# Typed pass: weighting and the aggregation matmuls moved to the start of each block, with index preparation two blocks ahead and the `oh` targets one block ahead

A Trainium2 kernel in raw Bass, reviewed for correctness before it was run.

## The reference

~~~python
import numpy as np
import jax
import jax.numpy as jnp
def _softmax(x, axis=-1):
    return jax.nn.softmax(x, axis=axis)
def _gelu(x):
    return jax.nn.gelu(x, approximate=True)
def _silu(x):
    return jax.nn.silu(x)
def _sigmoid(x):
    return jax.nn.sigmoid(x)
def _layernorm(x, axis=-1, eps=1e-05):
    m = jnp.mean(x, axis=axis, keepdims=True)
    v = jnp.var(x, axis=axis, keepdims=True)
    return (x - m) / jnp.sqrt(v + eps)
def _scatter_add(tgt, idx, src, axis=0):
    return tgt.at[idx].add(src)
def _segment_sum(src, seg, n):
    return jax.ops.segment_sum(src, seg, n)
kernel_name = 'mk_gnn_resnorm_d4_gnn_r8_47b7a5'
def setup_inputs(seed: int=0):
    np.random.seed(seed)
    _w = jnp.asarray
    def _rec_inputs():
        import jax
        import jax.numpy as jnp
        _gk = jax.random.key(seed)
        x = -0.0005121 + 1.001 * jax.random.normal(jax.random.fold_in(_gk, 1), (12500, 64), jnp.float32)
        _s = jax.random.randint(jax.random.fold_in(_gk, 2), (200000,), 0, 12500, jnp.int32)
        _d = jax.random.randint(jax.random.fold_in(_gk, 3), (200000,), 0, 12500, jnp.int32)
        _loop = jnp.arange(12500, dtype=jnp.int32)
        src = jnp.concatenate([_s, _d, _loop])
        dst = jnp.concatenate([_d, _s, _loop])
        _o = jnp.argsort(dst, stable=True)
        src = src[_o]
        dst = dst[_o]
        edge_attr_32 = 0.000216709 + 1.00012 * jax.random.normal(jax.random.fold_in(_gk, 12), (412500, 32), jnp.float32)
        edge_type_64 = jax.random.randint(jax.random.fold_in(_gk, 14), (412500,), 0, 64, jnp.int32)
        edge_weight1 = jax.random.uniform(jax.random.fold_in(_gk, 15), (412500, 1), jnp.float32, 0.0, 0.999998)
        return (x, src, dst, edge_attr_32, edge_type_64, edge_weight1)
    x, src, dst, edge_attr_32, edge_type_64, edge_weight1 = _rec_inputs()
    def _L0_gnn_setup():
        import jax, jax.numpy as jnp
        import numpy as np
        N_NODES = 6250
        N_EDGES = 200000
        IN_F = 64
        OUT_F = 64
        NUM_RELS = 64
        NUM_BASES = 64
        BN_EPS = 1e-05
        key = jax.random.key(seed)
        ks = jax.random.split(key, 12)
        node_feats = jax.random.normal(ks[0], (N_NODES, IN_F), dtype=jnp.float32)
        src = jax.random.randint(ks[1], (N_EDGES,), 0, N_NODES, dtype=jnp.int32)
        dst = jax.random.randint(ks[2], (N_EDGES,), 0, N_NODES, dtype=jnp.int32)
        etype = jax.random.randint(ks[3], (N_EDGES,), 0, NUM_RELS, dtype=jnp.int32)
        norm = jax.random.uniform(ks[4], (N_EDGES, 1), dtype=jnp.float32)
        basis = jax.random.normal(ks[5], (NUM_BASES, IN_F, OUT_F), dtype=jnp.float32) * (1.0 / np.sqrt(IN_F))
        comp = jax.random.normal(ks[6], (NUM_RELS, NUM_BASES), dtype=jnp.float32) * (1.0 / np.sqrt(NUM_BASES))
        bias = jnp.zeros((OUT_F,), dtype=jnp.float32)
        res_w = jax.random.normal(ks[7], (OUT_F, IN_F), dtype=jnp.float32) * (1.0 / np.sqrt(IN_F))
        res_b = jnp.zeros((OUT_F,), dtype=jnp.float32)
        gamma = jnp.ones((OUT_F,), dtype=jnp.float32)
        beta = jnp.zeros((OUT_F,), dtype=jnp.float32)
        return {'node_feats': node_feats, 'src': src, 'dst': dst, 'etype': etype, 'norm': norm, 'basis': basis, 'comp': comp, 'bias': bias, 'res_w': res_w, 'res_b': res_b, 'gamma': gamma, 'beta': beta}
    _L0_gnn_all = _L0_gnn_setup()
    _L0_gnn_in = {k: v for k, v in _L0_gnn_all.items() if k in ('basis', 'comp', 'bias', 'res_w', 'res_b', 'gamma', 'beta')}
    del _L0_gnn_all
    def _L1_gnn_setup():
        import jax, jax.numpy as jnp
        import numpy as np
        from jax.ops import segment_sum
        N_NODES = 12500
        N_EDGES = 200000
        IN_CH, HIDDEN, OUT_CH = (64, 128, 64)
        def _gcn_prep(edge_index, n_nodes):
            loops = jnp.arange(n_nodes, dtype=edge_index.dtype)
            src = jnp.concatenate([edge_index[0], loops])
            dst = jnp.concatenate([edge_index[1], loops])
            deg = segment_sum(jnp.ones_like(dst, dtype=jnp.float32), dst, num_segments=n_nodes)
            dinv = jax.lax.rsqrt(jnp.maximum(deg, 1.0))
            norm = dinv[src] * dinv[dst]
            return (src, dst, norm)
        def _gcn_conv(h, W, b, src, dst, norm, n_nodes):
            m = h @ W
            agg = segment_sum(m[src] * norm[:, None], dst, num_segments=n_nodes)
            return agg + b
        key = jax.random.key(seed)
        ks = jax.random.split(key, 6)
        x = jax.random.normal(ks[0], (N_NODES, IN_CH), dtype=jnp.float32)
        edge_index = jax.random.randint(ks[1], (2, N_EDGES), 0, N_NODES, dtype=jnp.int32)
        W1 = jax.random.normal(ks[2], (IN_CH, HIDDEN), dtype=jnp.float32) * (1.0 / np.sqrt(IN_CH))
        b1 = jnp.zeros((HIDDEN,), dtype=jnp.float32)
        W2 = jax.random.normal(ks[3], (HIDDEN, OUT_CH), dtype=jnp.float32) * (1.0 / np.sqrt(HIDDEN))
        b2 = jnp.zeros((OUT_CH,), dtype=jnp.float32)
        return {'x': x, 'edge_index': edge_index, 'W1': W1, 'b1': b1, 'W2': W2, 'b2': b2}
    _L1_gnn_all = _L1_gnn_setup()
    _L1_gnn_in = {k: v for k, v in _L1_gnn_all.items() if k in ('W1', 'b1', 'W2', 'b2')}
    del _L1_gnn_all
    def _L2_gnn_setup():
        import jax, jax.numpy as jnp
        import numpy as np
        N_NODES = 6250
        N_EDGES = 100000
        D_NODE = 64
        D_EDGE = 32
        D_HID = 128
        def _mlp(x, W1, b1, W2, b2):
            return jax.nn.relu(x @ W1 + b1) @ W2 + b2
        key = jax.random.key(seed)
        ks = jax.random.split(key, 12)
        inp = {'nodes': jax.random.normal(ks[0], (N_NODES, D_NODE), dtype=jnp.float32), 'row': jax.random.randint(ks[1], (N_EDGES,), 0, N_NODES, dtype=jnp.int32), 'col': jax.random.randint(ks[2], (N_EDGES,), 0, N_NODES, dtype=jnp.int32), 'edge_features': jax.random.normal(ks[3], (N_EDGES, D_EDGE), dtype=jnp.float32)}
        d_in_msg = 2 * D_NODE + D_EDGE
        inp['mW1'] = jax.random.normal(ks[4], (d_in_msg, D_HID), dtype=jnp.float32) / np.sqrt(d_in_msg)
        inp['mb1'] = jnp.zeros((D_HID,), dtype=jnp.float32)
        inp['mW2'] = jax.random.normal(ks[5], (D_HID, D_NODE), dtype=jnp.float32) / np.sqrt(D_HID)
        inp['mb2'] = jnp.zeros((D_NODE,), dtype=jnp.float32)
        d_in_upd = 2 * D_NODE
        inp['uW1'] = jax.random.normal(ks[6], (d_in_upd, D_HID), dtype=jnp.float32) / np.sqrt(d_in_upd)
        inp['ub1'] = jnp.zeros((D_HID,), dtype=jnp.float32)
        inp['uW2'] = jax.random.normal(ks[7], (D_HID, D_NODE), dtype=jnp.float32) / np.sqrt(D_HID)
        inp['ub2'] = jnp.zeros((D_NODE,), dtype=jnp.float32)
        return inp
    _L2_gnn_all = _L2_gnn_setup()
    _L2_gnn_in = {k: v for k, v in _L2_gnn_all.items() if k in ('mW1', 'mb1', 'mW2', 'mb2', 'uW1', 'ub1', 'uW2', 'ub2')}
    del _L2_gnn_all
    def _L3_gnn_setup():
        import jax, jax.numpy as jnp
        import numpy as np
        N_NODES = 12500
        key = jax.random.key(seed)
        k1, k2 = jax.random.split(key)
        x = jax.random.normal(k1, (N_NODES, 64), dtype=jnp.float32)
        edge_index = jax.random.randint(k2, (2, 156250), 0, N_NODES, dtype=jnp.int64)
        return {'x': x, 'edge_index': edge_index}
    _L3_gnn_all = _L3_gnn_setup()
    _L3_gnn_in = {k: v for k, v in _L3_gnn_all.items() if k in ()}
    del _L3_gnn_all
    return {'x': x, 'src': src, 'dst': dst, 'edge_attr_32': edge_attr_32, 'edge_type_64': edge_type_64, 'edge_weight1': edge_weight1, 'L0_gnn_basis': _L0_gnn_in['basis'], 'L0_gnn_comp': _L0_gnn_in['comp'], 'L0_gnn_bias': _L0_gnn_in['bias'], 'L0_gnn_res_w': _L0_gnn_in['res_w'], 'L0_gnn_res_b': _L0_gnn_in['res_b'], 'L0_gnn_gamma': _L0_gnn_in['gamma'], 'L0_gnn_beta': _L0_gnn_in['beta'], 'L1_gnn_W1': _L1_gnn_in['W1'], 'L1_gnn_b1': _L1_gnn_in['b1'], 'L1_gnn_W2': _L1_gnn_in['W2'], 'L1_gnn_b2': _L1_gnn_in['b2'], 'L2_gnn_mW1': _L2_gnn_in['mW1'], 'L2_gnn_mb1': _L2_gnn_in['mb1'], 'L2_gnn_mW2': _L2_gnn_in['mW2'], 'L2_gnn_mb2': _L2_gnn_in['mb2'], 'L2_gnn_uW1': _L2_gnn_in['uW1'], 'L2_gnn_ub1': _L2_gnn_in['ub1'], 'L2_gnn_uW2': _L2_gnn_in['uW2'], 'L2_gnn_ub2': _L2_gnn_in['ub2']}
def reference(x, src, dst, edge_attr_32, edge_type_64, edge_weight1, L0_gnn_basis, L0_gnn_comp, L0_gnn_bias, L0_gnn_res_w, L0_gnn_res_b, L0_gnn_gamma, L0_gnn_beta, L1_gnn_W1, L1_gnn_b1, L1_gnn_W2, L1_gnn_b2, L2_gnn_mW1, L2_gnn_mb1, L2_gnn_mW2, L2_gnn_mb2, L2_gnn_uW1, L2_gnn_ub1, L2_gnn_uW2, L2_gnn_ub2):
    import jax
    import jax.numpy as jnp
    def _L0_gnn_ref(node_feats, src, dst, etype, norm, basis, comp, bias, res_w, res_b, gamma, beta):
        import jax, jax.numpy as jnp
        import numpy as np
        N_NODES = 6250
        N_EDGES = 200000
        IN_F = 64
        OUT_F = 64
        NUM_RELS = 64
        NUM_BASES = 64
        BN_EPS = 1e-05
        N = node_feats.shape[0]
        R = comp.shape[0]
        W = jnp.einsum('rb,bio->rio', comp, basis)
        msg = node_feats[src] * norm
        seg = etype.astype(jnp.int32) * N + dst
        s = jax.ops.segment_sum(msg, seg, num_segments=R * N)
        s = s.reshape(R, N, -1)
        h = jnp.einsum('rni,rio->no', s, W) + bias
        h = jax.nn.relu(h)
        res = jax.nn.relu(node_feats @ res_w.T + res_b)
        y = h + res
        mean = jnp.mean(y, axis=0)
        var = jnp.var(y, axis=0)
        return (y - mean) * jax.lax.rsqrt(var + BN_EPS) * gamma + beta
    def _L1_gnn_ref(x, edge_index, W1, b1, W2, b2):
        import jax, jax.numpy as jnp
        import numpy as np
        from jax.ops import segment_sum
        N_NODES = 12500
        N_EDGES = 200000
        IN_CH, HIDDEN, OUT_CH = (64, 128, 64)
        def _gcn_prep(edge_index, n_nodes):
            loops = jnp.arange(n_nodes, dtype=edge_index.dtype)
            src = jnp.concatenate([edge_index[0], loops])
            dst = jnp.concatenate([edge_index[1], loops])
            deg = segment_sum(jnp.ones_like(dst, dtype=jnp.float32), dst, num_segments=n_nodes)
            dinv = jax.lax.rsqrt(jnp.maximum(deg, 1.0))
            norm = dinv[src] * dinv[dst]
            return (src, dst, norm)
        def _gcn_conv(h, W, b, src, dst, norm, n_nodes):
            m = h @ W
            agg = segment_sum(m[src] * norm[:, None], dst, num_segments=n_nodes)
            return agg + b
        n = x.shape[0]
        src, dst, norm = _gcn_prep(edge_index, n)
        h1 = jax.nn.relu(_gcn_conv(x, W1, b1, src, dst, norm, n))
        h2 = _gcn_conv(h1, W2, b2, src, dst, norm, n)
        return h2
    def _L2_gnn_ref(nodes, row, col, edge_features, mW1, mb1, mW2, mb2, uW1, ub1, uW2, ub2):
        import jax, jax.numpy as jnp
        import numpy as np
        N_NODES = 6250
        N_EDGES = 100000
        D_NODE = 64
        D_EDGE = 32
        D_HID = 128
        def _mlp(x, W1, b1, W2, b2):
            return jax.nn.relu(x @ W1 + b1) @ W2 + b2
        msg_in = jnp.concatenate([nodes[row], nodes[col], edge_features], axis=-1)
        messages = _mlp(msg_in, mW1, mb1, mW2, mb2)
        aggregated = jax.ops.segment_sum(messages, col, num_segments=nodes.shape[0])
        upd_in = jnp.concatenate([nodes, aggregated], axis=-1)
        return _mlp(upd_in, uW1, ub1, uW2, ub2)
    def _L3_gnn_ref(x, edge_index):
        import jax, jax.numpy as jnp
        import numpy as np
        N_NODES = 12500
        col = edge_index[1]
        messages = x[col]
        out = jax.ops.segment_sum(messages, col, num_segments=x.shape[0])
        return out
    edge_index = jnp.stack([src, dst])
    x = _layernorm(x + _L0_gnn_ref(x, src, dst, edge_type_64, edge_weight1, L0_gnn_basis, L0_gnn_comp, L0_gnn_bias, L0_gnn_res_w, L0_gnn_res_b, L0_gnn_gamma, L0_gnn_beta), axis=-1)
    x = _layernorm(x + _L1_gnn_ref(x, edge_index, L1_gnn_W1, L1_gnn_b1, L1_gnn_W2, L1_gnn_b2), axis=-1)
    x = _layernorm(x + _L2_gnn_ref(x, src, dst, edge_attr_32, L2_gnn_mW1, L2_gnn_mb1, L2_gnn_mW2, L2_gnn_mb2, L2_gnn_uW1, L2_gnn_ub1, L2_gnn_uW2, L2_gnn_ub2), axis=-1)
    x = _layernorm(x + _L3_gnn_ref(x, edge_index), axis=-1)
    return x
_drawn_inputs = setup_inputs
def setup_inputs(seed=0):
    import zlib
    import numpy as np
    out = dict(_drawn_inputs(seed))
    spreads = {'L0_gnn_bias': (0.0, 0.8),
     'L0_gnn_res_b': (0.0, 0.733),
     'L0_gnn_gamma': (1.0, 0.2),
     'L0_gnn_beta': (0.0, 0.1),
     'L1_gnn_b1': (0.0, 0.1),
     'L1_gnn_b2': (0.0, 0.1),
     'L2_gnn_mb1': (0.0, 0.1),
     'L2_gnn_mb2': (0.0, 0.1),
     'L2_gnn_ub1': (0.0, 0.8),
     'L2_gnn_ub2': (0.0, 0.791)}
    factors = {}
    for name, (base, spread) in spreads.items():
        noise = np.random.default_rng([zlib.crc32(name.encode()), seed]).standard_normal(out[name].shape)
        drawn = base * np.exp(spread * noise) if base else spread * noise
        out[name] = jnp.asarray(drawn.astype(out[name].dtype))
    for name, factor in factors.items():
        out[name] = (out[name] * factor).astype(out[name].dtype)
    return out
~~~

## The kernel before

This version passed the check below.

Parts that the change does not touch are left out, as marked.

~~~python
import numpy as np
import concourse.bass as bass
from concourse import mybir
from contextlib import ExitStack
F32 = mybir.dt.float32
I32 = mybir.dt.int32
BF16 = mybir.dt.bfloat16
ALU = mybir.AluOpType
ACT = mybir.ActivationFunctionType
AX = mybir.AxisListType
N = 12500
E = 412500
P = 128
NT = 98
NP = NT * P
LAST = N - (NT - 1) * P
K = 24
KB = 26
EB = K * P
NB = 135
NR = 64
NQ = K // 4
ACCW = NP + P
NPAD = NB * EB - E
KL = -(-E // P) - (NB - 1) * K
FAR = 1 << 20
NCH = NB * K
MW = 4 * K + 1
KA = 25
NA = -(-E // (P * KA))
LA = -(-E // P) - (NA - 1) * KA
NPA = NA * KA * P - E
NCA = NA * KA
MA = 5 * KA + 1
W = 5
D = KA * W
HD = NT // 2 * D
GN = 4
GC = KA // GN
GM = KA - (GN - 1) * GC
TR = -(-KA // 3)
RS = GM * ((W + 1) * NT + P)
PC_N = 7
GRP = [(g * 4, min(4, NT - g * 4)) for g in range((NT + 3) // 4)]
EPS = 1e-5
def build(nc, x, xT, meta, metaA, dstp, d0, d0s, jrow, half, dstr, wgt, efT, base, basa, ident, iota, basis, compT, l0v, res_wT,
          W1, l1b1, W2, l1b2, mW1, mb1, mW2, mb2, uW1, ub1, uW2, ub2, out):
    ctx = ExitStack()
    with ctx:
        def sb(name, shape, dt=F32):
            return ctx.enter_context(nc.sbuf_tensor(name, shape, dt))
        def dram(name, shape, dt=F32):
            return nc.dram_tensor(name, shape, dt).ap()
# ... lines 54 to 66 left out
        X = sb("X", [P, NT * 64])
        Z = sb("Z", [P, NT * 65])
# ... lines 69 to 82 left out
        G = [big[:, j * KB * P:(j + 1) * KB * P] for j in range(2)]
        OH = [big[:, (j + 2) * KB * P:(j + 3) * KB * P] for j in range(2)]
# ... lines 85 to 87 left out
        PT_ = ctx.enter_context(nc.psum_tensor("ps", [P, 4096], F32))
        PS = [PT_[:, 512 * i:512 * (i + 1)] for i in range(8)]
# ... lines 90 to 92 left out
        B3 = [big[:, NT * 64 * q:NT * 64 * (q + 1)].rearrange("p (t f) -> p t f", f=64) for q in range(2)]
        def bc_f(v, t=NT, f=64):
            return v.unsqueeze(2).to_broadcast([P, t, f])
        def bc_t(v, t, f):
            return v.unsqueeze(1).to_broadcast([P, t, f])
        stored = ctx.enter_context(nc.semaphore("stored"))
        DENSE = {}
        def phase(names, body):
# ... lines 101 to 107 left out
            DENSE.update({n: ctx.enter_context(nc.semaphore(n)) for n in names if n not in DENSE})
# ... lines 109 to 111 left out
        GENERAL = ["sa", "sb", "st", "sv", "su", "sn", "sz", "sl", "sq", "sr", "sx", "sw", "sk"]
        def edge_phase(names, body, *swdge):
            own = {n: ctx.enter_context(nc.semaphore(f"p{len(used)}_{n}")) for n in ("sg", "sh", "sc") + swdge}
# ... lines 115 to 123 left out
        def short_blocks(e, turn, count):
# ... lines 125 to 129 left out
            turn(count - 1, 0, count // 2)
        def at(b, n):
            return type(b) is int and b == n
        def reg(e, v):
            return v if type(v) is int else e.snap(v)
        def chain(eng, sem):
# ... lines 136 to 144 left out
        def ytab(sm, block, s):
            def loc(name, shape, dt=F32):
                return s.enter_context(nc.sbuf_tensor(name, shape, dt))
# ... lines 148 to 152 left out
            R = [loc(f"R{q}", [P, 4096], BF16) for q in range(3)]
# ... lines 154 to 164 left out
            H = 2048
            LO, HI = slice(0, 64), slice(64, P)
# ... lines 167 to 202 left out
            def _(e):
                link = chain(e, sm["sp"])
                flags = chain(e, sm["fl"])
                outside = (lambda: nc.gpsimd.tensor_copy(da, di),
# ... lines 207 to 210 left out
                           lambda: nc.gpsimd.tensor_scalar(da, da, (W + 1) / 2, None, ALU.subtract),
                           lambda: nc.gpsimd.tensor_tensor(da, da, da, ALU.mult),
                           lambda: nc.gpsimd.tensor_scalar(da, da, (W / 2) ** 2, None, ALU.is_gt),
                           lambda: nc.gpsimd.tensor_scalar(lo_, lo_, -0.5, None, ALU.is_lt),
# ... lines 215 to 238 left out
            def _(e):
# ... lines 240 to 248 left out
                for t in range(NT):
                    e.wait_ge(sm["sp"], 7 * (t // 4 + 1))
                    q, a = (t // 4) % 2, slice((t % 4) * P, (t % 4 + 1) * P)
                    for c in range(8):
                        if t:
                            e.wait_ge(sm["cv" if c % 2 == 0 else "ca"], 4 * (t - 1) + c // 2 + 1)
                        o = slice(c * 512, (c + 1) * 512)
                        nc.tensor.matmul(PS[c][:, :], xA[q][:, a], R[0][:, o], start=True, stop=False)
# ... lines 257 to 272 left out
            def _(e):
# ... lines 274 to 292 left out
                link(nc.vector.tensor_scalar(sb_, sb_, sj, None, ALU.is_gt))
                link(nc.vector.scalar_tensor_tensor(out=sa, in0=sa, scalar=1.0, in1=sb_, op0=ALU.add, op1=ALU.mult))
                nc.vector.tensor_scalar(slot[0:D, :], sa, 1.0, None, ALU.subtract)
                evac(e, 0, "cv", nc.vector.tensor_copy, range(8, NT - 8))
# ... lines 297 to 323 left out
        def typed_pass(sm, block, s):
            table = Yd.rearrange("n (r o) -> (n r) o", o=64)
            def loc(name, shape, dt=F32):
                return s.enter_context(nc.sbuf_tensor(name, shape, dt))
            gv = [big[:, KA * 65 * j:KA * 65 * (j + 1)].rearrange("p (k f) -> p k f", f=65) for j in range(2)]
            o0, o1 = KA * 130, KA * 130 + KA * P
            oh = big[:, o0:o1].rearrange("p (k n) -> p k n", n=P)
            aj = [Z[:, 0:HD].bitcast(BF16), big[:, o1:o1 + HD].bitcast(BF16)]
            aw = [a.rearrange("p (c k d) -> p c k d", c=NT, k=KA) for a in aj]
# ... lines 333 to 335 left out
            olo = [ring[j][:, GM * (W + 1) * NT:RS].rearrange("p (k v) -> p k v", v=P) for j in range(2)]
            rl = [loc(f"rl{j}", [P, KA]) for j in range(2)]
            cl = [loc(f"cl{j}", [P, 2 * KA], I32) for j in range(2)]
            vw = [loc(f"vw{j}", [P, 2 * KA]) for j in range(2)]
            TL = -(-LA // 3)
            chunks = [slice(GC * g, GC * (g + 1) if g < GN - 1 else KA) for g in range(GN)]
            def copied(b, t):
                return 3 * b + t // 3 + 1
            ag = [PS[0][0:65, P * j:P * (j + 1)] for j in range(2)]
            pw = [PS[0][:, 2 * P + KA * j:2 * P + KA * (j + 1)] for j in range(2)]
            iof = PS[1][:, 0:W * NT]
            trip = [PT_[:, 1024 + 1536 * q:2560 + 1536 * q].rearrange("p (s x) -> p s x", s=3)[:, :, 0:W * NT].rearrange(
                "p s (d c) -> p c s d", c=NT) for q in range(2)]
            wgt_ = [mt[j][:, MA - KA:MA].bitcast(F32) for j in range(2)]
            def two(v):
                return v.rearrange("p (s k) -> p s k", k=KA)
            def sync(e):
                def load(b, j):
                    e.dma_start(mt[j][:, :], metaA[b]).then_inc(sm[f"m{j}"], 16)
                def store(b, j, i):
                    if at(b, NA - 1):
                        e.wait_ge(sm[f"av{(TL - 1) % 3}"], copied(b, TL - 1))
                    else:
                        e.wait_ge(sm[f"av{(TR - 1) % 3}"], reg(e, copied(b, TR - 1)))
                    e.dma_start(Aj[j][i], aj[j]).then_inc(sm[f"o{j}"], 16)
                def turn(b, j, i):
                    if type(b) is not int or b + 2 < NA:
                        b = reg(e, b)
                        e.wait_ge(sm["pw"], reg(e, b + 1))
                        load(b + 2, j)
                    store(b, j, i)
                load(0, 0)
                load(1, 1)
                short_blocks(e, turn, NA)
                for j in range(2):
                    e.wait_ge(sm[f"m{j}"], 16 * (NA // 2 + 1 - j))
                    e.wait_ge(sm[f"o{j}"], 16 * (NA // 2 + 2 - j))
            def gpsimd(e):
                def turn(b, j, i):
                    if not at(b, 0):
                        e.wait_ge(sm["pe"], reg(e, b))
                    e.wait_ge(sm["ix"], reg(e, b + 1))
                    e.sem_inc(sm["pool"], 1)
                    for k in range(LA if at(b, NA - 1) else KA):
                        e.indirect_dma_start(
                            gv[j][:, k, 0:64], None, table,
                            bass.IndirectOffsetOnAxis(ap=ix[j][:, k:k + 1], axis=0)).then_inc(sm[f"g{j}"], 16)
                short_blocks(e, turn, NA)
            def vector(e):
                for h in range(4):
                    n = min(P, W * NT - P * h)
                    nc.vector.tensor_scalar(iof[:, P * h:P * h + n], io[:, 0:n], float(P * h), None,
                                            ALU.add).then_inc(sm["io"], 1)
                nc.vector.memset(oex[1][:, GM - 1, :], 0.0).then_inc(sm["io"], 1)
                nc.vector.memset(olo[1][:, GM - 1, :], 0.0).then_inc(sm["io"], 1)
                for j in range(2):
                    nc.vector.memset(gv[j][:, :, 64:65], 1.0).then_inc(sm["io"], 1)
                def prep(b, j, loaded, n):
                    e.wait_ge(sm[f"m{j}"], loaded)
                    nc.vector.scalar_tensor_tensor(out=ix[j][:, :], in0=mt[j][:, 0:KA], scalar=float(NR),
                                                   in1=mt[j][:, KA:2 * KA], op0=ALU.mult, op1=ALU.add).then_inc(sm["ix"], 1)
                    nc.vector.tensor_scalar(cl[j][:, 0:KA], mt[j][:, 0:KA], 7, None, ALU.logical_shift_right)
                    nc.vector.tensor_scalar(cl[j][:, KA:2 * KA], mt[j][:, 0:KA], P - 1, None, ALU.bitwise_and)
                    nc.vector.tensor_tensor(vw[j][:, 0:KA], mt[j][:, 2 * KA:3 * KA], mt[j][:, 3 * KA:4 * KA], ALU.subtract)
                    nc.vector.tensor_tensor(vw[j][:, KA:2 * KA], mt[j][:, 3 * KA + 1:4 * KA + 1], mt[j][:, 2 * KA:3 * KA],
                                            ALU.subtract)
                    nc.vector.tensor_tensor(rl[j][:, :], mt[j][:, 2 * KA:3 * KA], mt[j][:, 3 * KA:3 * KA + 1].to_broadcast([P, KA]),
                                            ALU.subtract).then_inc(sm["pr"], 1)
                    e.wait_ge(sm["pr"], n)
                    nc.vector.scalar_tensor_tensor(out=two(vw[j][:, :]), in0=two(vw[j][:, :]), scalar=float(NT),
                                                   in1=bc_t(cl[j][:, 0:KA], 2, KA), op0=ALU.mult,
                                                   op1=ALU.add).then_inc(sm["vw"], 1)
                def group(j, g, n):
                    r, k = g % 2, chunks[g]
                    m = k.stop - k.start
                    nc.vector.tensor_tensor(one[r][:, 0:m, :], bc_t(iof, m, W * NT), bc_f(vw[j][:, k], m, W * NT), ALU.is_equal)
                    nc.vector.tensor_tensor(oex[r][:, 0:m, :], bc_t(iof[:, 0:NT], m, NT),
                                            bc_f(vw[j][:, KA:2 * KA][:, k], m, NT), ALU.is_equal)
                    nc.vector.tensor_tensor(olo[r][:, 0:m, :], bc_t(iof[:, 0:P], m, P),
                                            bc_f(cl[j][:, KA:2 * KA][:, k], m, P), ALU.is_equal).then_inc(sm[f"gb{g}"], 1)
                def add(b, j):
                    at = e.value_load(basea[0:1, bass.ds(b, 1)], min_val=0, max_val=N)
                    dst = acc[0:65, bass.ds(at, P)]
                    nc.vector.tensor_tensor(dst, dst, ag[j], ALU.add).then_inc(sm["acc"], 1)
                def weight(j):
                    nc.vector.tensor_copy(pw[j], wgt_[j]).then_inc(sm["pw"], 1)
                def turn(b, j, i):
                    first, last, b = at(b, 0), at(b, NA - 1), reg(e, b)
                    n, c0, c1, c2 = reg(e, b + 1), reg(e, 3 * b), reg(e, 3 * b + 1), reg(e, 3 * b + 2)
                    kn = LA if last else KA
                    if not first:
                        e.wait_ge(sm["cm0"], c0)
                    e.wait_ge(sm["vw"], n)
                    group(j, 0, n)
                    if not first:
                        e.wait_ge(sm["mul"], b)
                    if not last:
                        prep(b + 1, 1 - j, 16 * (i + 1 + j), reg(e, b + 2))
                    e.wait_ge(sm["cm0"], c1)
                    group(j, 1, n)
                    e.wait_ge(sm["pe"], n)
                    nc.vector.tensor_tensor(oh[:, 0:kn, :], bc_t(iof[:, 0:P], kn, P), bc_f(rl[j][:, 0:kn], kn, P), ALU.is_equal)
                    e.wait_ge(sm["cm2"], c1)
                    group(j, 2, n)
                    if not first:
                        add(b - 1, 1 - j)
                    if not last:
                        weight(1 - j)
                    e.wait_ge(sm["cm1"], c2)
                    group(j, 3, n)
                    e.wait_ge(sm[f"g{j}"], 16 * KA * i + 16 * kn)
                    nc.vector.tensor_tensor(gv[j][:, 0:kn, 0:64], gv[j][:, 0:kn, 0:64], bc_f(pw[j][:, 0:kn], kn, 64),
                                            ALU.mult).then_inc(sm["mul"], 1)
                e.wait_ge(sm["io"], 8)
                prep(0, 0, 16, 1)
                weight(0)
                short_blocks(e, turn, NA)
                e.wait_ge(sm["pe"], NA + 1)
                add(NA - 1, 0)
            def tensor(e):
                e.sem_inc(sm["pe"], 1)
                def turn(b, j, i):
                    first, last, b = at(b, 0), at(b, NA - 1), reg(e, b)
                    n, done = reg(e, b + 1), [reg(e, 3 * b + h) for h in range(4)]
                    for k in range(LA if last else KA):
                        g, t = min(k // GC, GN - 1), k // 3
                        c = k - GC * g
                        r = g % 2
                        q = 2 + 3 * ((j + t) % 2) + k % 3
                        if c == 0:
                            e.wait_ge(sm[f"gb{g}"], n)
                        if k % 3 == 0:
                            if t >= 2 or not first:
                                e.wait_ge(sm[f"av{(t - 2) % 3}"], done[(t - 2) // 3 + 1])
                        nc.tensor.matmul(PS[q][:, 0:W * NT], olo[r][:, c, :], one[r][:, c, :], start=True, stop=False)
                        pr, pc = (r, c - 1) if c else (1 - r, GC - 1 if g else GM - 1)
                        mm = nc.tensor.matmul(PS[q][:, 0:NT], olo[pr][:, pc, :], oex[pr][:, pc, :], start=False, stop=True)
                        if k % 3 == 2 or k == (LA if last else KA) - 1:
                            mm.then_inc(sm[f"cm{t % 3}"], 1)
                    e.wait_ge(sm["mul"], n)
                    kn = LA if last else KA
                    for k in range(kn):
                        mm = nc.tensor.matmul(ag[j], gv[j][:, k, :], oh[:, k, :], start=(k == 0), stop=(k == kn - 1))
                    mm.then_inc(sm["pe"], 1)
                short_blocks(e, turn, NA)
            def scalar(e):
                e.sem_inc(sm["o0"], 16)
                e.sem_inc(sm["o1"], 16)
                def turn(b, j, i):
                    done = [reg(e, 3 * b + h) for h in (1, 2, 3)]
                    e.wait_ge(sm[f"o{j}"], 16 * i + 16)
                    for t in range(TL if at(b, NA - 1) else TR):
                        e.wait_ge(sm[f"cm{t % 3}"], done[t // 3])
                        m = min(3, KA - 3 * t)
                        nc.scalar.activation(aw[j][:, :, 3 * t:3 * t + m, :], trip[(j + t) % 2][:, :, 0:m, :],
                                             ACT.Copy).then_inc(sm[f"av{t % 3}"], 1)
                short_blocks(e, turn, NA)
            choose(sm, block, {"sync": sync, "gpsimd": gpsimd, "vector": vector, "tensor": tensor, "scalar": scalar},
                   general(sm, table, True, False))
        def conv(table, tag, stores):
            def body(sm, block, s):
                wz = big[:, 0:NT * 96].bitcast(BF16).rearrange("p (t f) -> p t f", f=192)
                HB = HD + P - D
                b0 = NT * 96 + HB // 2
                buf = [big[:, NT * 96:b0].bitcast(BF16),
                       s.enter_context(nc.sbuf_tensor(f"cb{tag}0", [P, HB], BF16))[:, :],
                       s.enter_context(nc.sbuf_tensor(f"cb{tag}1", [P, HB], BF16))[:, :],
                       Z[:, 0:HB // 2].bitcast(BF16)]
                rest = [s.enter_context(nc.sbuf_tensor(f"cr{tag}{j}", [P, PT * 64], F32))[:, :].rearrange("p (t f) -> p t f", f=64)
                        for j in range(2)]
                tt = [s.enter_context(nc.sbuf_tensor(f"ct{tag}{j}", [P, 64], F32)) for j in range(2)]
                tp = [s.enter_context(nc.sbuf_tensor(f"cp{tag}{j}", [P, 192], BF16)) for j in range(2)]
                sel = [s.enter_context(nc.sbuf_tensor(f"cs{tag}{j}", [P, D], BF16)) for j in range(2)]
                pa = [PS[j][:, 0:192] for j in range(2)]
                pt = [PS[2 + j][0:64, 0:D] for j in range(2)]
                def load(e, h, b, j, i):
                    u = 2 * j + h
                    if type(b) is int:
                        e.wait_ge(sm["zf"], 3)
                    e.wait_ge(sm["fr"], 2 * b + (h + 1))
                    e.dma_start(buf[u][:, 0:HD], Aj[j][i][:, HD * h:HD * (h + 1)]).then_inc(sm[f"w{u}"], 16)
                def sync(e):
                    blocks(e, lambda b, j, i: load(e, 0, b, j, i), NA)
                def scalar(e):
                    def split():
                        for c in range(PC_N + 1):
                            if c < PC_N:
                                nc.scalar.activation(wz[:, PC[c], 0:64], z3[:, PC[c], :], ACT.Copy).then_inc(sm["s1"], 1)
                            if c:
# ... lines 525 to 530 left out
                def vector(e):
# ... lines 532 to 549 left out
                    def add(b, j):
                        at = e.value_load(basea[0:1, bass.ds(b, 1)], min_val=0, max_val=N)
                        e.wait_ge(sm["tr"], b + 3)
                        e.wait_ge(sm["ct"], b + 2)
                        dst = acc[0:64, bass.ds(at, D)]
                        nc.vector.tensor_tensor(dst, dst, pt[j], ALU.add).then_inc(sm["ct"], 1)
                    def turn(b, j, i):
                        if type(b) is not int or b:
                            add(b - 1, 1 - j)
                        t, p = tt[j][0:D, :], tp[j][0:D, :]
                        e.wait_ge(sm["tr"], b + 1)
                        nc.vector.tensor_scalar(sel[j][0:D, :], io[0:D, 0:D], slot[0:D, bass.ds(b, 1)], None,
                                                ALU.is_equal).then_inc(sm["ce"], 1)
                        e.wait_ge(sm["fr"], 2 * b + 6)
                        nc.vector.tensor_copy(t, pa[j][0:D, 0:64]).then_inc(sm["ce"], 1)
# ... lines 565 to 567 left out
                        for q in (0, 1):
                            e.wait_ge(sm["ce"], 8 * b + (20 + 2 * q))
                            nc.vector.tensor_copy(p[:, 64 * q:64 * q + 64], t).then_inc(sm["ce"], 1)
                            e.wait_ge(sm["ce"], 8 * b + (21 + 2 * q))
                            nc.vector.tensor_tensor(p[:, 128:192] if q else t, t, p[:, 64 * q:64 * q + 64],
                                                    ALU.subtract).then_inc(sm["ce"], 1)
                    blocks(e, turn, NA)
                    add(NA - 1, 0)
                def tensor(e):
# ... lines 577 to 586 left out
                    def turn(b, j, i):
                        e.wait_ge(sm["ce"], 8 * b + 4)
                        for h in range(2):
                            e.wait_ge(sm[f"w{2 * j + h}"], 16 * i + 16)
                            for c in range(NT // 2):
                                t = NT // 2 * h + c
                                if type(b) is int and t % PT == 0:
                                    e.wait_ge(sm["s5"], t // PT + 1)
                                last = nc.tensor.matmul(pa[j], buf[2 * j + h][:, D * c:D * c + P], wz[:, t, :],
                                                        start=(t == 0), stop=(t == NT - 1))
                            last.then_inc(sm["fr"], 1)
                            if h == 0 and (type(b) is not int or b):
                                place(b - 1, 1 - j)
                    blocks(e, turn, NA, lambda: e.wait_ge(sm["zf"], 4))
# ... lines 601 to 617 left out
        def general(sm, table, typed, wide, stores=0):
            F = P if wide else 65 if typed else 64
            FG = P if wide else 64
            L = 11 if wide else 9
# ... lines 622 to 634 left out
            def sync(e):
# ... lines 636 to 638 left out
                if wide:
                    e.dma_start(wA[0:32, 0:128], mW1[128:160, :]).then_inc(sm["sw"], 16)
                else:
                    e.sem_inc(sm["sw"], 16)
                def f(b, k, c):
# ... lines 644 to 695 left out
            def vector(e):
# ... lines 697 to 703 left out
                def f(b, k, c):
# ... lines 705 to 733 left out
                    elif typed:
                        nc.vector.tensor_scalar(msg[:, 0:64], msg[:, 0:64], wS, None, ALU.mult).then_inc(sm["sv"], 1)
                    assert n[0] == L, n[0]
                    e.wait_ge(sm["su"], c + 1)
# ... lines 738 to 745 left out
        PT = 14
        NPC = NT // PT
        PC = [slice(p * PT, (p + 1) * PT) for p in range(NPC)]
        def ln_vector(e, link, sm, src, d, sq, pre=None):
            def step(p):
                if p < NPC:
# ... lines 752 to 755 left out
                    nc.vector.scalar_tensor_tensor(out=d[:, c, :], in0=bc_f(st1[:, c], PT), scalar=-1.0 / 64,
                                                   in1=src[:, c, :], op0=ALU.mult, op1=ALU.add).then_inc(sm["ld"], 1)
                if p:
                    e.wait_ge(sm["lq"], p)
                    link(nc.vector.tensor_reduce(st2[:, PC[p - 1]], sq[:, PC[p - 1], :], AX.X, ALU.add))
                if p == NPC:
                    nc.vector.tensor_scalar(st2[:, :], st2[:, :], 1.0 / 64, EPS, ALU.mult, ALU.add).then_inc(sm["v"], 1)
            return step
        def ln_scalar(e, sm, d, sq, p):
# ... lines 765 to 769 left out
        def dense0(sm, block, s):
# ... lines 771 to 778 left out
            NG = len(GRP)
            def real(g):
                t0, n = GRP[g]
                return slice(t0 * P, min((t0 + n) * P, N))
            def at(p):
                return -(-PT * (p + 1) // 4) - 1
            @block.sync
            def _(e):
# ... lines 787 to 789 left out
                for g, (t0, n) in enumerate(GRP):
                    if g >= 3:
                        e.wait_ge(sm["pe"], g - 2)
                    e.dma_start(xt[0:64, g % 3, 0:n * P], xT[:, t0 * P:(t0 + n) * P]).then_inc(sm[f"x{g % 3}"], 16)
                write_table(e, sm, Td)
            @block.tensor
            def _(e):
                e.wait_ge(sm["w"], 16)
                e.wait_ge(sm["one"], 3)
                for g, (t0, n) in enumerate(GRP):
                    e.wait_ge(sm[f"x{g % 3}"], 16 * (g // 3 + 1))
                    if g >= 3:
                        e.wait_ge(sm["rl"], g - 2)
                    nc.tensor.matmul(PS[g % 3][:, 0:n * P], wA[:, 0:128], xt[:, g % 3, 0:n * P],
                                     start=True, stop=True).then_inc(sm["pe"], 1)
                for g, (t0, n) in enumerate(GRP):
                    e.wait_ge(sm["sc"], g + 1)
# ... lines 807 to 814 left out
            def _(e):
# ... lines 816 to 820 left out
                for g, (t0, n) in enumerate(GRP):
                    c = real(g)
                    e.wait_ge(sm["rl"], g + 1)
                    nc.vector.scalar_tensor_tensor(out=acc[0:64, c], in0=acc[0:64, c], scalar=neg,
                                                   in1=tr[:, g % 3, 0:c.stop - c.start], op0=ALU.max, op1=ALU.add,
                                                   accum_out=sums[:, g:g + 1]).then_inc(sm["y"], 1)
                e.wait_ge(sm["y"], NG)
                link(nc.vector.tensor_reduce(mean, sums, AX.X, ALU.add))
                nc.vector.tensor_scalar(mean, mean, -1.0 / N, None, ALU.mult).then_inc(sm["bd"], 1)
                e.wait_ge(sm["bq"], NPC)
                link(nc.vector.tensor_reduce(var, sqs, AX.X, ALU.add))
                nc.vector.tensor_scalar(var, var, 1.0 / N, EPS, ALU.mult, ALU.add).then_inc(sm["v"], 1)
                e.wait_ge(sm["r"], 1)
                e.wait_ge(sm["bd"], 1)
# ... lines 835 to 857 left out
                for p in range(NPC):
                    nc.vector.tensor_tensor(z3[:, PC[p], :], d3[:, PC[p], :], bc_f(dr[:, PC[p]], PT),
                                            ALU.mult).then_inc(sm["tv"], 1)
                for p in range(NPC):
                    nc.vector.tensor_tensor(x3[:, PC[p], :], d3[:, PC[p], :], bc_f(st2[:, PC[p]], PT), ALU.mult)
                nc.vector.memset(acc[0:64, NP:ACCW], 0.0)
            @block.scalar
            def _(e):
                e.wait_ge(sm["cv"], 64)
                for g, (t0, n) in enumerate(GRP):
                    e.wait_ge(sm["pe"], g + 1)
                    if g >= 3:
                        e.wait_ge(sm["y"], g - 2)
                    nc.scalar.activation(tr[:, g % 3, 0:n * P], PS[g % 3][0:64, 0:n * P], ACT.Relu,
                                         bias=resb).then_inc(sm["rl"], 1)
                e.wait_ge(sm["y"], NG)
                e.wait_ge(sm["bd"], 1)
# ... lines 875 to 900 left out
        def to_acc(e, sm, F):
            for g, (t0, n) in enumerate(GRP):
# ... lines 903 to 905 left out
                for t in range(n):
                    last = nc.tensor.transpose(PS[6 + g % 2][0:F, t * P:(t + 1) * P], z65[:, t0 + t, 0:F], idt[:, :])
                last.then_inc(sm["at"], 1)
        def acc_copies(e, sm, F):
            for g, (t0, n) in enumerate(GRP):
                e.wait_ge(sm["at"], g + 1)
                nc.scalar.activation(acc[0:F, t0 * P:(t0 + n) * P], PS[6 + g % 2][0:F, 0:n * P],
                                     ACT.Copy).then_inc(sm["ac"], 1)
        def dense1(sm, block, s):
            hT = [OH[1][:, 512 * q:512 * q + 512] for q in range(2)]
            d2 = OH[0][:, 0:NT]
            NG = len(GRP)
# ... lines 918 to 935 left out
            def _(e):
                e.wait_ge(sm["w"], 48)
                def first(g):
                    t0, n = GRP[g]
                    if g >= 2:
# ... lines 941 to 965 left out
            def _(e):
# ... lines 967 to 969 left out
                for g, (t0, n) in enumerate(GRP):
                    e.wait_ge(sm["q"], g + 1)
                    r = PS[2 + g % 2][:, 0:n * 64].rearrange("p (t f) -> p t f", f=64)
                    nc.vector.tensor_tensor(z3[:, t0:t0 + n, :], r, bc_f(d2[:, t0:t0 + n], n, 64),
                                            ALU.mult).then_inc(sm["z"], 1)
                    if g >= 1:
                        back(e, g - 1)
# ... lines 977 to 987 left out
        def dense1b(sm, block, s):
# ... lines 989 to 991 left out
            NG = len(GRP)
# ... lines 993 to 1009 left out
            def _(e):
                for g, (t0, n) in enumerate(GRP):
                    if g >= 2:
                        e.wait_ge(sm["ev"], g - 1)
                    for t in range(n):
                        last = nc.tensor.transpose(PS[g % 2][:, t * P:(t + 1) * P], acc[:, (t0 + t) * P:(t0 + t + 1) * P],
                                                   idt[:, :])
                    last.then_inc(sm["pe"], 1)
                e.wait_ge(sm["w"], 32)
                def tr(g):
# ... lines 1020 to 1042 left out
            def _(e):
# ... lines 1044 to 1046 left out
                for g, (t0, n) in enumerate(GRP):
                    e.wait_ge(sm["pe"], g + 1)
                    a = PS[g % 2][:, 0:n * P].rearrange("p (t f) -> p t f", f=P)[:, :, 0:64]
                    nc.vector.tensor_tensor(z3[:, t0:t0 + n, :], a, bc_f(dinv[:, t0:t0 + n], n, 64),
                                            ALU.mult).then_inc(sm["ev"], 1)
                e.wait_ge(sm["ev"], NG)
                e.wait_ge(sm["xb"], 1)
# ... lines 1054 to 1060 left out
                for p in range(NPC):
                    nc.vector.tensor_tensor(x3[:, PC[p], :], z3[:, PC[p], :], bc_f(st2[:, PC[p]], PT),
                                            ALU.mult).then_inc(sm["tv"], 1)
                for g, (t0, n) in enumerate(GRP):
                    e.wait_ge(sm["pp"], 2 * g + 2)
# ... lines 1066 to 1068 left out
                    nc.vector.tensor_tensor(pq[g % 3][:, 0:n, 128:256], b,
                                            bc_t(vec(V_MB1, 128), n, P), ALU.add).then_inc(sm["eq"], 1)
            @block.gpsimd
            def _(e):
                nc.gpsimd.tensor_tensor(x3, x3, bc_t(vec(V_B2), NT, 64), ALU.add).then_inc(sm["xb"], 1)
                e.wait_ge(sm["ev"], NG)
                nc.gpsimd.memset(acc[:, :], 0.0)
# ... lines 1076 to 1095 left out
        def wide(sm, block, s):
            HR, ST = 96, 3
            C = K // ST
            HK, NH, SW = K // 2, K * P // 2, C * P
# ... lines 1100 to 1104 left out
            te = [Z[:, 0:K * P], s.enter_context(nc.sbuf_tensor("te", [P, K * P], F32))[:, :]]
            dr = s.enter_context(nc.sbuf_tensor("dr", [HR, K * P], I32))
            total = s.enter_context(nc.sbuf_tensor("total", [P, P], F32))
            qw = [[s.enter_context(nc.sbuf_tensor(f"qw{j}{h}", [P, P], F32)) for h in range(2)] for j in range(2)]
# ... lines 1109 to 1112 left out
            def sync(e):
# ... lines 1114 to 1120 left out
                def turn(b, j, i):
                    if type(b) is not int or b + 2 < NB:
                        e.wait_ge(sm["x2"], reg(e, b + 2))
                        load(b + 2, j)
                load(0, 0)
# ... lines 1126 to 1132 left out
            def gpsimd(e):
                def turn(b, j, i):
                    if not at(b, 0):
                        e.wait_ge(sm["x2"], reg(e, b))
                    e.wait_ge(sm[f"m{j}"], 16 * i + 16)
                    e.sem_inc(sm["pool"], 1)
# ... lines 1139 to 1143 left out
            def vector(e):
                e.sem_inc(sm["x2"], 1)
                nc.vector.tensor_copy(ioP, io[:, :]).then_inc(sm["io"], 1)
                def prep(j, loaded, n, row):
                    e.wait_ge(sm[f"m{j}"], loaded)
                    nc.vector.tensor_scalar(col, mt[j][0:HR, 3 * K:4 * K].rearrange("p (h k) -> p h k", h=2)[:, :, 0],
                                            pcol[0:HR, :], None, ALU.add)
# ... lines 1151 to 1154 left out
                    nc.vector.tensor_tensor(te[j][0:HR, :].rearrange("p (h n) -> p h n", h=2),
                                            dr[:, :].rearrange("p (h n) -> p h n", h=2),
                                            col.unsqueeze(2).to_broadcast([HR, 2, NH]), ALU.is_equal).then_inc(sm["ot"], 1)
                def targets(j):
                    nc.vector.tensor_tensor(oh[j], bc_t(ioP, K, P), bc_f(rel[j][:, 0:K], K, P),
                                            ALU.is_equal).then_inc(sm["oh"], 1)
                def gather(q, j, n):
                    e.wait_ge(sm[f"p{q}"], n)
# ... lines 1163 to 1170 left out
                def add_parts(b):
                    e.wait_ge(sm["ag"], b)
                    nc.vector.tensor_reduce(total[:, :], ag.rearrange("p (s f) -> p f s", s=3), AX.X,
                                            ALU.add).then_inc(sm["sm"], 1)
# ... lines 1175 to 1179 left out
                def turn(b, j, i):
                    first, last, b = at(b, 0), at(b, NB - 1), reg(e, b)
                    n = reg(e, b + 1)
                    if not last:
                        prep(1 - j, 16 * (i + 1 + j), reg(e, b + 2), 16 * b + 32)
                    e.wait_ge(sm[f"g{j}"], 16 * K * i + 16 * (KL if last else K))
                    gather(0, j, n)
                    if last:
# ... lines 1188 to 1211 left out
            def scalar(e):
                def load(b, j):
                    for h in range(2):
                        at = e.value_load(halfi[0:1, bass.ds(2 * b + h, 1)], min_val=0, max_val=N)
                        e.dma_start(qw[j][h][0:HR, :], Qd[bass.ds(at, HR), :]).then_inc(sm[f"f{j}"], 16)
                def high(q, n):
                    e.wait_ge(sm[f"x{q}"], n)
# ... lines 1219 to 1238 left out
            def tensor(e):
# ... lines 1240 to 1245 left out
                def agg(j, q, chunks=K):
# ... lines 1247 to 1251 left out
                    if C * (q + 1) >= chunks:
                        last.then_inc(sm["ag"], 1)
                def turned_sum(n):
                    e.wait_ge(sm["sm"], n)
# ... lines 1256 to 1278 left out
        def dense2(sm, block, s):
# ... lines 1280 to 1287 left out
            NG = len(GRP)
            def at(p):
                return -(-PT * (p + 1) // 4) + 2
            @block.sync
# ... lines 1292 to 1299 left out
            def _(e):
                e.wait_ge(sm["w"], 64)
                def first(g):
                    t0, n = GRP[g]
                    if g >= 2:
# ... lines 1305 to 1349 left out
            def _(e):
# ... lines 1351 to 1387 left out
                for p in range(NPC):
                    nc.vector.tensor_tensor(x3[:, PC[p], :], z3[:, PC[p], :], bc_f(st2[:, PC[p]], PT),
                                            ALU.mult).then_inc(sm["tv"], 1)
            @block.scalar
            def _(e):
# ... lines 1393 to 1434 left out
def kernel(**inputs):
# ... lines 1436 to 1455 left out
    arrays = {
# ... lines 1457 to 1465 left out
        "jrow": np.tile(np.arange(W, dtype=np.float32), KA)[:, None],
# ... lines 1467 to 1472 left out
        "iota": np.tile(np.arange(P, dtype=np.float32), (P, 1)),
# ... lines 1474 to 1492 left out
    for name, a in arrays.items():
        a = np.ascontiguousarray(a)
        feed[f"in_{name}"] = a
        args[name] = nc.dram_tensor(f"in_{name}", a.shape, mybir.dt.from_np(a.dtype), kind="ExternalInput").ap()
    args["out"] = nc.dram_tensor("out_0", (P, NT, 64), F32, kind="ExternalOutput").ap()
# ... lines 1498 to 1502 left out
~~~

## The change

The change shortens the dependency chain of the typed edge pass. Each block now starts by multiplying its gathered rows by their weights. TensorE then runs the 25 aggregation matmuls while VectorE builds the one-hot groups. Gather indices, ranks and weights are prepared two blocks ahead in the same-parity buffers, and the `oh` targets are built one block ahead, so gathers and metadata loads can start earlier.

~~~diff
--- before.py
+++ after.py
@@ -389,12 +389,13 @@
                 nc.vector.memset(oex[1][:, GM - 1, :], 0.0).then_inc(sm["io"], 1)
                 nc.vector.memset(olo[1][:, GM - 1, :], 0.0).then_inc(sm["io"], 1)
                 for j in range(2):
                     nc.vector.memset(gv[j][:, :, 64:65], 1.0).then_inc(sm["io"], 1)
-                def prep(b, j, loaded, n):
+                def indices(j, loaded):
                     e.wait_ge(sm[f"m{j}"], loaded)
                     nc.vector.scalar_tensor_tensor(out=ix[j][:, :], in0=mt[j][:, 0:KA], scalar=float(NR),
                                                    in1=mt[j][:, KA:2 * KA], op0=ALU.mult, op1=ALU.add).then_inc(sm["ix"], 1)
+                def prep(j, n):
                     nc.vector.tensor_scalar(cl[j][:, 0:KA], mt[j][:, 0:KA], 7, None, ALU.logical_shift_right)
                     nc.vector.tensor_scalar(cl[j][:, KA:2 * KA], mt[j][:, 0:KA], P - 1, None, ALU.bitwise_and)
                     nc.vector.tensor_tensor(vw[j][:, 0:KA], mt[j][:, 2 * KA:3 * KA], mt[j][:, 3 * KA:4 * KA], ALU.subtract)
                     nc.vector.tensor_tensor(vw[j][:, KA:2 * KA], mt[j][:, 3 * KA + 1:4 * KA + 1], mt[j][:, 2 * KA:3 * KA],
@@ -418,46 +419,58 @@
                     dst = acc[0:65, bass.ds(at, P)]
                     nc.vector.tensor_tensor(dst, dst, ag[j], ALU.add).then_inc(sm["acc"], 1)
                 def weight(j):
                     nc.vector.tensor_copy(pw[j], wgt_[j]).then_inc(sm["pw"], 1)
+                def targets(j, n, kn):
+                    e.wait_ge(sm["pe"], n)
+                    nc.vector.tensor_tensor(oh[:, 0:kn, :], bc_t(iof[:, 0:P], kn, P), bc_f(rl[j][:, 0:kn], kn, P), ALU.is_equal)
                 def turn(b, j, i):
-                    first, last, b = at(b, 0), at(b, NA - 1), reg(e, b)
+                    first, last, more = at(b, 0), at(b, NA - 1), type(b) is not int or b + 2 < NA
+                    nxt = LA if at(b, NA - 2) else KA
+                    b = reg(e, b)
                     n, c0, c1, c2 = reg(e, b + 1), reg(e, 3 * b), reg(e, 3 * b + 1), reg(e, 3 * b + 2)
                     kn = LA if last else KA
+                    e.wait_ge(sm[f"g{j}"], 16 * KA * i + 16 * kn)
+                    nc.vector.tensor_tensor(gv[j][:, 0:kn, 0:64], gv[j][:, 0:kn, 0:64], bc_f(pw[j][:, 0:kn], kn, 64),
+                                            ALU.mult).then_inc(sm["mul"], 1)
+                    if more:
+                        indices(j, 16 * i + 32)
                     if not first:
                         e.wait_ge(sm["cm0"], c0)
                     e.wait_ge(sm["vw"], n)
                     group(j, 0, n)
                     if not first:
-                        e.wait_ge(sm["mul"], b)
-                    if not last:
-                        prep(b + 1, 1 - j, 16 * (i + 1 + j), reg(e, b + 2))
+                        add(b - 1, 1 - j)
                     e.wait_ge(sm["cm0"], c1)
                     group(j, 1, n)
-                    e.wait_ge(sm["pe"], n)
-                    nc.vector.tensor_tensor(oh[:, 0:kn, :], bc_t(iof[:, 0:P], kn, P), bc_f(rl[j][:, 0:kn], kn, P), ALU.is_equal)
                     e.wait_ge(sm["cm2"], c1)
                     group(j, 2, n)
-                    if not first:
-                        add(b - 1, 1 - j)
-                    if not last:
-                        weight(1 - j)
                     e.wait_ge(sm["cm1"], c2)
                     group(j, 3, n)
-                    e.wait_ge(sm[f"g{j}"], 16 * KA * i + 16 * kn)
-                    nc.vector.tensor_tensor(gv[j][:, 0:kn, 0:64], gv[j][:, 0:kn, 0:64], bc_f(pw[j][:, 0:kn], kn, 64),
-                                            ALU.mult).then_inc(sm["mul"], 1)
+                    if more:
+                        prep(j, reg(e, b + 3))
+                        weight(j)
+                    if not last:
+                        targets(1 - j, reg(e, b + 2), nxt)
                 e.wait_ge(sm["io"], 8)
-                prep(0, 0, 16, 1)
-                weight(0)
+                for j in range(2):
+                    indices(j, 16)
+                    prep(j, j + 1)
+                    weight(j)
+                targets(0, 1, KA)
                 short_blocks(e, turn, NA)
                 e.wait_ge(sm["pe"], NA + 1)
                 add(NA - 1, 0)
             def tensor(e):
                 e.sem_inc(sm["pe"], 1)
                 def turn(b, j, i):
                     first, last, b = at(b, 0), at(b, NA - 1), reg(e, b)
                     n, done = reg(e, b + 1), [reg(e, 3 * b + h) for h in range(4)]
+                    e.wait_ge(sm["mul"], n)
+                    kn = LA if last else KA
+                    for k in range(kn):
+                        mm = nc.tensor.matmul(ag[j], gv[j][:, k, :], oh[:, k, :], start=(k == 0), stop=(k == kn - 1))
+                    mm.then_inc(sm["pe"], 1)
                     for k in range(LA if last else KA):
                         g, t = min(k // GC, GN - 1), k // 3
                         c = k - GC * g
                         r = g % 2
@@ -471,13 +484,8 @@
                         pr, pc = (r, c - 1) if c else (1 - r, GC - 1 if g else GM - 1)
                         mm = nc.tensor.matmul(PS[q][:, 0:NT], olo[pr][:, pc, :], oex[pr][:, pc, :], start=False, stop=True)
                         if k % 3 == 2 or k == (LA if last else KA) - 1:
                             mm.then_inc(sm[f"cm{t % 3}"], 1)
-                    e.wait_ge(sm["mul"], n)
-                    kn = LA if last else KA
-                    for k in range(kn):
-                        mm = nc.tensor.matmul(ag[j], gv[j][:, k, :], oh[:, k, :], start=(k == 0), stop=(k == kn - 1))
-                    mm.then_inc(sm["pe"], 1)
                 short_blocks(e, turn, NA)
             def scalar(e):
                 e.sem_inc(sm["o0"], 16)
                 e.sem_inc(sm["o1"], 16)
~~~

## The check

The check is the build for the chip, then a run in the instruction-level simulator with its race detector on. The run must end, and the outputs must be finite and agree with the reference within bounds. The ways it can end:

A. it passes
B. a data race: two accesses to the same memory (SBUF, PSUM or DRAM) that nothing orders, a PSUM bank conflict among them
C. a semaphore race: a wait that different increments can meet, or an increment or clear that is not ordered with a wait and can change what the wait sees
D. deadlock or hang: instructions wait on each other for ever, whether the build finds the cycle, the simulator stops, or the run times out
E. NaN or inf turns up in an output or on the way
F. wrong values: finite, but they differ from the reference by more than the check allows
G. a read of memory that was never written or still holds another tile's data, or an access out of bounds
H. the build refuses the kernel: no space, an operand or instruction that the hardware rules do not allow, or a check of the builder such as low-precision accumulation
I. the chip stops the program with an error

## The review, before the run

Sizes: `NA` = 129, `KA` = 25, `LA` = 23, groups of 6, 6, 6 and 7, and nine trips per full block. The body of `short_blocks` is not shown. The unchanged sync guard `b + 2 < NA` implies that blocks 127 and 128 arrive as plain integers, so `more` and `nxt` resolve correctly.

**Counts**
- `ix`, `pr`, `vw` and `pw` reach 2 in the setup, then b+3 in turn b. Block b needs b+1, which was produced in turn b-2. Turn 128 needs `vw` ≥ 129, and 2 + 127 = 129. Safe.
- `m{j}`: `indices(j, 16 * i + 32)` matches the initial load plus i+1 loads by sync. Sync overwrites `mt[j]` only after `pw` ≥ b+1, and `weight` is the last reader of `mt[j]`. Safe.
- `pe`: it starts at 1, and ag(b) raises it to b+2. `targets(1 - j, reg(e, b + 2), nxt)` therefore waits for ag(b) before replacing `oh`. The final wait for 130 is met.
- Deadlock: ag(b) needs mult(b), which needs gathers(b), which need ag(b-2) and the indices from turn b-2. Load(b+2) sits behind store(b-1), which needs only block b-1's finished groups. There is no cycle.

**Buffers**
- `ix[j]` is rewritten after the full `g{j}` wait, so the gathers have finished with it.
- `gv[j]` is refilled only after `pe` ≥ b, when ag(b-2) is done.
- The `one`/`oex`/`olo` ring keeps its `cm0`, `cm2` and `cm1` waits. The carried last column in ring 1 is still read before group 3 replaces it.
- `rl` is covered by the `pr` wait before `targets` reads it.
- `pw[j]` is written at the end of turn b, after `cm0` ≥ 3b+1. That count lies behind ag(b), and so behind mult(b)'s read.
- `prep(j, …)` now rewrites `cl[j]` and `vw[j]` directly after `group(j, 3, n)` reads them. This is write-after-read on one in-order engine. It is probably harmless, though the old order had waits in between.

**PSUM bank 0, the least trusted place**

`ag[0]`, `ag[1]`, `pw[0]` and `pw[1]` are all slices of `PS[0]`. The Trainium skill's PSUM page says that two engines on one bank and quadrant collide even at disjoint columns, so splitting `ag` by column does not separate them.

In the old order, `add(b - 1, 1 - j)` came before mult(b). PE could not start ag(b) until `mul` rose, so the read of bank 0 and the next writes to it never met.

In the new turn, mult(b) comes first and releases `e.wait_ge(sm["mul"], n)` on PE. PE then writes `ag[j]` in partitions 0–64 of bank 0. VectorE goes on through `indices`, the waits `cm0` ≥ 3b and `vw` ≥ b+1, and group 0. It then runs `add(b - 1, 1 - j)`, reading `ag[1-j]` in the same bank and partitions.

`cm0` ≥ 3b belongs to block b-1, and `vw` is VectorE's own count. The first wait that implies ag(b) is finished is `e.wait_ge(sm["cm0"], c1)`, one line after the add. The `pe` ≥ b+1 wait in the previous turn's `targets` covers only ag(b-1). Nothing orders the add against ag(b).

The times are close enough to overlap. Group 0 is 6·(490+98+128) = 4296 elements, about 4.5 µs at one per cycle, plus fixed costs. ag(b) is 25 fp32 matmuls of 128 columns, probably 5 µs or more. The pattern first appears in turn 1 and repeats every block.

The other bank 0 accesses hold: mult and `weight` lie outside any ag, and `iof` has bank 1 to itself. The one-hot matmuls stay in banks 2–7.

**Numerics and shapes**

The values and the accumulation order are unchanged. The tail uses 23 columns in the gather, mult, `oh` and ag alike. One more snapped register per turn is a small build risk.

A 0.20, B 0.69, C 0.03, D 0.03, E 0.01, F 0.01, G 0.01, H 0.01, I 0.01

Forecast: B

## The result

The version failed with a data race.

~~~text
RaceCondition: Single-core race (core 0)
WRITE(cl0) without proper synchronization with prior op READ(cl0) which is DVE instruction #457, but this WRITE is only synchronized with DVE instructions through #454.
Prior Instruction I-7232 : DVE TensorTensor out=[dt.bfloat16@ring1_set+4116:[[5012, 128], [1, 896]]] in=[dt.float32@ps_set+512:[[4096, 128], [0, 7], [1, 128]], dt.int32@cl0_set+43:[[50, 128], [1, 7], [0, 128]]] op=AluOpType.is_equal  update:S[gb3]++1
Current Instruction I-7234 : DVE TensorScalarPtr out=[dt.int32@cl0_set+25:[[50, 128], [1, 25]]] in=[dt.int32@mt0_set:[[126, 128], [1, 25]], 127] op0=AluOpType.bitwise_and reverse0=False op1=AluOpType.bypass reverse1=False apply_transpose=False is_tensor_scalar_addr=False is_scalar_tensor_tensor=False is_tensor_tensor_scan=False negate_second_output=False 
~~~

## The repair

A later version passed the same check. Against the failing version:

~~~diff
--- before.py
+++ after.py
@@ -432,31 +432,32 @@
                     e.wait_ge(sm[f"g{j}"], 16 * KA * i + 16 * kn)
                     nc.vector.tensor_tensor(gv[j][:, 0:kn, 0:64], gv[j][:, 0:kn, 0:64], bc_f(pw[j][:, 0:kn], kn, 64),
                                             ALU.mult).then_inc(sm["mul"], 1)
                     if more:
                         indices(j, 16 * i + 32)
                     if not first:
                         e.wait_ge(sm["cm0"], c0)
                     e.wait_ge(sm["vw"], n)
                     group(j, 0, n)
-                    if not first:
-                        add(b - 1, 1 - j)
                     e.wait_ge(sm["cm0"], c1)
                     group(j, 1, n)
                     e.wait_ge(sm["cm2"], c1)
                     group(j, 2, n)
                     e.wait_ge(sm["cm1"], c2)
                     group(j, 3, n)
                     if more:
+                        e.wait_ge(sm["gb3"], n)
                         prep(j, reg(e, b + 3))
-                        weight(j)
                     if not last:
                         targets(1 - j, reg(e, b + 2), nxt)
+                        add(b, j)
+                    if more:
+                        weight(j)
                 e.wait_ge(sm["io"], 8)
                 for j in range(2):
                     indices(j, 16)
                     prep(j, j + 1)
                     weight(j)
                 targets(0, 1, KA)
                 short_blocks(e, turn, NA)
                 e.wait_ge(sm["pe"], NA + 1)
                 add(NA - 1, 0)
~~~

## Which parts matter

Each of these was run through the same check:

- only the part of the repair at lines 441 to 442 (from `if not first:`) of the failing version: failed with a data race, as before
- only the part of the repair at lines 450 to 454 (from `prep(j, reg(e, b + 3))`) of the failing version: failed with a data race ("RaceCondition: Single-core race (core 0) / READ(acc) without proper synchronization with prior op WRITE(acc) which is DVE instruction #465, but this READ is only synchronized with DVE instructions through #462. / Prior Instruction I-7252 : DVE TensorTensor out=[dt.float32@acc_set:R[DVE_tmp_7255][[12672, 65], [1, 128]]] in=[dt.float32@acc_set:R[DVE_tmp_7255][[12672, 65], [1, 128]], dt.float32@ps_set:[[4096, 65], [1, 128]]] op=AluOpType.add  update:S[acc]++1")

## Why

**The fault.** `prep(j, reg(e, b + 3))` now stands directly after `group(j, 3, n)`, and both use the parity-`j` buffers. The last instruction of group 3 reads `cl[j][:, KA:2 * KA][:, k]` with `k` = 18 to 24, which is columns 43 to 49 of `cl[j]`. That matches the message's `cl0_set+43` with 7 entries. The second instruction of `prep` writes `cl[j][:, KA:2 * KA]`, columns 25 to 49, which is `cl0_set+25` with 25 entries. The columns overlap, and no wait stands between the two.

**The numbers.** Group 3 has three VectorE instructions, the last of them #457 with `S[gb3]++1`. Group 2 therefore ends at #454. The last wait before group 3 is `e.wait_ge(sm["cm1"], c2)`, with `c2 = 3b + 2`. The second `cm1` increment of a block comes from t = 4, that is k = 12 to 14. TensorE reaches those only after waiting for `gb2`. So the wait proves VectorE done through #454 and no further, exactly as reported. The first instruction of `prep` writes columns 0 to 24, which group 3 does not read, so the second is the first to clash. The `vw[j]` writes that follow overlap group 3's reads in the same way.

By code order the pattern first occurs in turn 0. The message does not name a trip.

**Why the earlier version passed.** It called `prep(b + 1, 1 - j, …)` on the other parity, after `e.wait_ge(sm["cm0"], c0)` and `e.wait_ge(sm["mul"], b)`. The last reader of those buffers was the previous turn's group 3, and both counts lie behind it: the `cm0` value 3b comes from t = 6 of block b-1, which needs `gb3`, and the `mul` increment came from the multiply after that group. The change moved `prep` to directly after the group 3 that reads its buffers, where no wait covers that group.

**The repair.** `e.wait_ge(sm["gb3"], n)` cures the race. `gb3` rises once per block, on the very instruction that #457 is, and n = b + 1 is the value after turn b's group 3. It adds a real order and does not merely silence the check. The line was never run alone; the part at 450 to 454, which contains it, gets past the `cl0` report.

That part alone then fails on `acc`. Counting from #457: five `prep` instructions end at #462 (the `pr` increment), the last `prep` instruction is #463, `oh` is #464, and #465 is the new `add(b, j)`. The old early `add(b - 1, 1 - j)` is still there and touches the same `acc` columns in the next turn. No wait covers #465; the `pr` wait reaches #462. That second report comes from applying half the move, which would also add blocks twice. It is not a second fault of the failing version.

Removing lines 441 to 442 alone fails as before, so the early `add` has nothing to do with the `cl0` report. The removal belongs with the moved `add`.

**Not settled.** By reading, the early `add` reads `ag[1-j]` in `PS[0]` while TensorE may be writing `ag[j]` in the same bank. The repair puts `add(b, j)` behind the `pe` wait in `targets`, after ag(b) and before the next `mul` release, which closes that gap. No run reported a bank conflict: each failing run stopped at another race. A version with only the `gb3` wait added was not run. What moving `weight(j)` contributes was not isolated; it is not needed to order `cl`.

## On a chip

Harm from the reported overwrite is unlikely but not excluded. The Trainium skill's page "VectorE: DVE Perf Modes" says that an instruction which is not held can start before earlier ones finish, but its measured failures are reads after writes, and one intervening instruction removed them; a write after a read is not measured there, and here one instruction, the shift, lies between. The unreported overlap in `PS[0]` would be worse on a chip if it happens, but no run shows it.

## The review in hindsight

The letter was right, but the cause the forecast rested on was not the one reported. The review found the exact place: "`prep(j, …)` now rewrites `cl[j]` and `vw[j]` directly after `group(j, 3, n)` reads them." It then closed the place with "This is write-after-read on one in-order engine. It is probably harmless, though the old order had waits in between."

What went unchecked was whether in-order issue satisfies the race detector. The code suggests that it does not. `prep` itself makes VectorE wait for VectorE with `e.wait_ge(sm["pr"], n)`, and the old turn waited on VectorE's own `mul` count before `prep`. Asking which group 3 instruction the `cm1` ≥ 3b+2 wait covers gives none, since t = 4 needs no group later than `gb2`.

Program order would also have ranked the two suspicions: the `prep` overwrite is already in turn 0, while the early `add` first runs in turn 1.

The bank 0 argument is neither confirmed nor refuted. The repair does move the `add` behind the `pe` wait, as that argument would ask, but no run reported a conflict there.

## What to carry to other kernels

When preparation code moves to sit next to the last reader of the same buffer, find the wait that proves that reader finished, even when both run on one engine. Follow each remaining wait back to the latest instruction it proves complete; a wait placed before the reader in the same engine's program cannot cover it. A wait that stood between reader and writer before a reordering may have ordered a buffer it does not name, as the old `cm0` and `mul` waits did for `cl` and `vw` here.
